# A change to a kernel

A Trainium2 kernel in raw Bass. Each change is traced through the code before it is run; then its result is given, and at the end why.

## The inputs

From the reference program:

~~~python
kernel_name = 'mk_recurrent_d1_jaxref_r8_d7aa6b'
~~~

The reference program's inputs, by name, type and shape:

~~~text
L0_attn_x: float32 [16, 512, 128]
L0_attn_conv_w: float32 [128, 1, 4]
L0_attn_conv_b: float32 [128]
L0_attn_W_r: float32 [128, 128]
L0_attn_b_r: float32 [128]
L0_attn_W_i: float32 [128, 128]
L0_attn_b_i: float32 [128]
L0_attn_log_a: float32 [128]
L0_attn_W_out: float32 [128, 128]
L0_attn_gamma: float32 [128]
L0_ffn_wqkv: float32 [2, 128, 1536]
L0_ffn_q_scale: float32 [2, 64]
L0_ffn_k_scale: float32 [2, 64]
L0_ffn_wo: float32 [2, 512, 128]
L0_ffn_ln_g: float32 [2, 128]
L0_ffn_ln_b: float32 [2, 128]
L0_ffn_w1: float32 [2, 128, 682]
L0_ffn_b1: float32 [2, 682]
L0_ffn_w2: float32 [2, 341, 128]
L0_ffn_b2: float32 [2, 128]
~~~

## The kernel

This version passes the check below. Parts that the changes do not touch are left out, as marked.

~~~python
from contextlib import ExitStack
import numpy as np
import concourse.bass as bass
from concourse import mybir
F32 = mybir.dt.float32
BF16 = mybir.dt.bfloat16
F32R = mybir.dt.float32r
ALU = mybir.AluOpType
ACT = mybir.ActivationFunctionType
AX = mybir.AxisListType.X
NB, L, D = 16, 512, 128
TPB = L // 128
NT = NB * TPB
DEPTH, HEADS, DH, WIN = 2, 8, 64, 64
INNER = HEADS * DH
HID = 341
CH = [(0, 128), (128, 128), (256, 85)]
# ... lines 18 to 20 left out
THREE = ((1, 0), (0, 1), (0, 0))
ATTN = "natural_log_exp_and_others"
def program(nc, d, out):
    ctx = ExitStack()
    with ctx:
        def sb(name, shape, dt=F32):
            return ctx.enter_context(nc.sbuf_tensor(name, shape, dt))
        def sem(name):
            return ctx.enter_context(nc.semaphore(name))
        X = sb("X", [128, NB * L])
        A = sb("A", [128, NB * L])
# ... lines 32 to 38 stand in the diff
        cols = sb("cols", [128, 32])
        gam = sb("gam", [128, 128])
        idf = sb("idf", [128, 128])
        idb = sb("idb", [128, 128], BF16)
        avg = sb("avg", [128, 128])
        mask = sb("mask", [128, 2, 128], BF16)
        cst = sb("cst", [128, 8])
        ab = sb("ab", [128, 16])
# ... lines 47 to 52 stand in the diff
        sums = sb("sums", [128, 16, 2])
        rr = sb("rr", [128, 16])
        nm = sb("nm", [128, 8])
        den = sb("den", [128, 8])
        rden = sb("rden", [128, 8])
        oT = sb("oT", [128, 4, L])
        h2, sq, rsd = (sb(n_, [128, L]) for n_ in ("h2", "sq", "rsd"))
        hsh = sb("hsh", [128, 2, L])
        side = sb("side", [128, 3, L])
        hT = sb("hT", [128, 2, 2, L], F32R)
        ps = ctx.enter_context(nc.psum_tensor("ps", [128, 8, 512], F32))
        def sp_(name, shape, dt=F32):
            return phase.enter_context(nc.sbuf_tensor(name, shape, dt))
        with ExitStack() as phase:
            t1, t2, t3, sqk = (sp_(n_, [128, 1024]) for n_ in ("t1", "t2", "t3", "sqk"))
            P, PT = (sp_(n_, [128, 8, 128]) for n_ in ("P", "PT"))
            qT = sp_("qT", [128, 4, 128])
# ... lines 70 to 79 stand in the diff
        ax, ez, u, dd, lnu, ru, half, nx, mx = (ab[:, i:i + 1] for i in range(9))
        hbr, hbi = ab[:, 9:10], ab[:, 10:11]
        tq = [t1, t3]
        xr = [side[:, 0, :], side[:, 1, :]]
        xnb = side[:, 2, :]
# ... lines 85 to 93 stand in the diff
        od = out.rearrange("b (t p) d -> b p t d", p=128)
        def lcol(l, j):
            return cols[:, 8 + 9 * l + j:9 + 9 * l + j]
        def seq(buf, b):
            return buf[:, b * L:(b + 1) * L]
        def tiles(buf):
            return buf.rearrange("p (t d) -> p t d", t=TPB)
        def heads(buf):
            return buf.rearrange("p (h e) -> p h e", e=DH)
# ... lines 103 to 111 stand in the diff
            sem(n_) for n_ in ("s_idf", "s_tab", "s_qks", "s_mask", "s_wts", "s_w1", "s_w2", "s_gam", "s_wq1", "s_hsh", "s_h2", "s_xa"))
        s_wq0 = [sem(f"s_wq0{c}") for c in range(3)]
        s_vlo = [sem(f"s_vlo{t}") for t in range(TPB)]
        s_vhi = [sem(f"s_vhi{t}") for t in range(TPB)]
        s_out = [sem("s_out0"), sem("s_out1")]
        s_qkv, s_vm, s_sim, s_tpq, s_tpk, s_tpp, s_av = (
            sem(n_) for n_ in ("s_qkv", "s_vm", "s_sim", "s_tpq", "s_tpk", "s_tpp", "s_av"))
        s_wo, s_mu, s_va, s_tx, s_mmo, s_ug, s_ua, s_y, s_gr, s_gi, s_te, s_b1 = (
            sem(n_) for n_ in ("s_wo", "s_mu", "s_va", "s_tx", "s_mmo", "s_ug", "s_ua", "s_y", "s_gr", "s_gi", "s_te", "s_b1"))
        s_sq, s_rr0, s_rr, s_PT, s_v, s_qk, s_o, s_e = (
            sem(n_) for n_ in ("s_sq", "s_rr0", "s_rr", "s_PT", "s_v", "s_qk", "s_o", "s_e"))
        s_x, s_sqh, s_rv, s_rs, s_ln0, s_ln, s_ez, s_lnu, s_whi, s_hnhi, s_gl, s_r, s_ti = (
            sem(n_) for n_ in ("s_x", "s_sqh", "s_rv", "s_rs", "s_ln0", "s_ln", "s_ez", "s_lnu", "s_whi",
                               "s_hnhi", "s_gl", "s_r", "s_ti"))
        s_dec, s_rt0, s_rt, s_osq, s_rms0, s_rms, s_s, s_th = (
            sem(n_) for n_ in ("s_dec", "s_rt0", "s_rt", "s_osq", "s_rms0", "s_rms", "s_s", "s_th"))
        s_cst, s_tabm, s_t2, s_ss0, s_ss, s_nm, s_rd, s_kt, s_wlo = (
            sem(n_) for n_ in ("s_cst", "s_tabm", "s_t2", "s_ss0", "s_ss", "s_nm", "s_rd", "s_kt", "s_wlo"))
        s_bn, s_st, s_dcy, s_dk, s_xadd, s_hc, s_hn, s_b1g, s_gh, s_oa = (
# ... lines 131 to 138 stand in the diff
            def ln_turn(b, bank):
                e.wait_ge(s_nrm, b + 1)
                for t in range(TPB):
                    k = e.transpose(ps[:, bank, t * 128:(t + 1) * 128], xnb[:, t * 128:(t + 1) * 128], idf[:])
                k.then_inc(s_tx, 1)
            def product(o, b, t, n):
                for j, (p, q) in enumerate(THREE):
                    k = mm(o, hT[:, b % 2, p, t * 128:(t + 1) * 128], wqkv[:, q, n * 512:(n + 1) * 512], j == 0, j == 2)
                return k
            def qk_proj(l, i):
# ... lines 149 to 154 left out
                if n:
                    e.wait_ge(s_t2, n)
                product(ps[:, 0, :], b, t, 0)
                product(ps[:, 1, :], b, t, 1).then_inc(s_qkv, 1)
            def v_proj(l, i):
                n = l * NT + i
                b, t = divmod(i, TPB)
                if i == 0:
                    e.wait_ge(s_wlo, 4 * l + 3)
                if i >= 4:
                    e.wait_ge(s_o, n - 3)
                elif i:
# ... lines 167 to 172 stand in the diff
                    e.wait_ge(s_xadd, 2 * (l * NB + b) + 2)
                elif (b := hit(i, 8)) is not None:
                    e.wait_ge(s_hc, l * NB + b + 1)
                elif (b := hit(i, 10)) is not None:
                    e.wait_ge(s_rv, l * NB + b + 1)
                elif l and (b := hit(i, 6)) is not None:
# ... lines 179 to 188 left out
            def turn_qk(l, i):
                n = l * NT + i
                c0 = tq[i % 2]
                e.wait_ge(s_tn, n + 1)
                if n > 1:
                    e.wait_ge(s_PT, n - 1)
                for c in range(4):
                    k = e.transpose(ps[:, 5, c * 128:(c + 1) * 128], c0[:, c * 128:(c + 1) * 128], idf[:])
                k.then_inc(s_tpq, 1)
                for c in range(4):
                    k = e.transpose(ps[:, 6, c * 128:(c + 1) * 128], c0[:, (4 + c) * 128:(5 + c) * 128], idf[:])
                k.then_inc(s_tpk, 1)
            def sims(l, i):
                n, t = l * NT + i, i % TPB
                e.wait_ge(s_qk, n + 1)
                e.wait_ge(s_kt, n + 1)
                if n == 0:
                    e.wait_ge(s_mask, 48)
                if n:
                    e.wait_ge(s_e, 2 * n)
                for hh, (p, _) in enumerate(HALF):
                    for w in range(2):
                        mm(ps[64 * w:64 * w + 64, 3 + hh, :].rearrange("p (c k) -> p c k", c=4), idb[p, p],
                           mask[p, min(t + w, 1), :].unsqueeze(1).to_broadcast([64, 4, 128]), True, False)
                for c in range(4):
                    for hh, (p, _) in enumerate(HALF):
                        for w in range(2):
                            k0 = (t % 2) * 128 + w * 64
                            k = mm(ps[64 * w:64 * w + 64, 3 + hh, c * 128:(c + 1) * 128], qT[p, c, 64 * w:64 * w + 64],
                                   kT[p, c, k0:k0 + 128], False, True)
                        if c == 3:
                            k.then_inc(s_sim, 1)
# ... lines 221 to 242 left out
            def proj(l, b, u, bank):
                for c in range(4):
                    k = mm(ps[:, bank, 0:256], wo[:, l, c, :], oT[:, c, u * 256:u * 256 + 256], c == 0, c == 3)
                k.then_inc(s_wo, 1)
            def mean(l, b, bank):
                e.wait_ge(s_h2, 32 * (l * NB + b + 1))
                mm(ps[:, bank, :], avg[:], h2[:]).then_inc(s_mu, 1)
            def var(l, b, bank):
                e.wait_ge(s_sqh, l * NB + b + 1)
# ... lines 252 to 261 stand in the diff
                a = seq(A, b)
# ... lines 263 to 294 stand in the diff
                    e.wait_ge(s_w2, 16 * (l + 1))
                if b:
                    e.wait_ge(s_xf, m)
                for j, (o, n) in enumerate(CH):
                    e.wait_ge(s_hxf, 3 * m + j + 1)
                    k = mm(ps[:, 6, :], w2[0:n, j, :], hxf[0:n, b % 2, j, :], j == 0, j == 2)
                k.then_inc(s_y, 1)
            def gates(b):
# ... lines 303 to 311 stand in the diff
                mm(ps[:, 7, :], wr[:, 0, :], cv[b % 2]).then_inc(s_gr, 1)
            def gates2(b):
                e.wait_ge(s_r, b + 1)
                mm(ps[:, 7, :], wr[:, 1, :], cv[b % 2]).then_inc(s_gi, 1)
            def end_turn(b):
                e.wait_ge(s_xf, NB + b + 1)
# ... lines 318 to 328 left out
            for l in range(DEPTH):
                if l:
                    e.wait_ge(s_ti, NB)
# ... lines 332 to 347 stand in the diff
                        side_free(l, i - 1)
                        ln_turn(b, 2)
# ... lines 350 to 359 stand in the diff
                        elif l == 0:
                            e.wait_ge(s_x, hit(i, -4) + 1)
                        elif hit(i, 10) is not None:
                            e.wait_ge(s_osq, hit(i, 6) + 1)
                    if (b := hit(i, 5)) is not None:
                        e.wait_ge(s_o, l * NT + 4 * b + 2)
                        if l == 0 and b == 0:
                            e.wait_ge(s_wts, 48)
                            e.wait_ge(s_x, 3)
# ... lines 369 to 373 left out
                        mean(l, b, 2)
                    if (b := hit(i, 10)) is not None:
# ... lines 376 to 404 stand in the diff
        def scalar(e):
            act = e.activation
            def ln_root(b):
                e.wait_ge(s_st, b + 1)
                act(rst[:], mv[:, :, 1], ACT.Ln, bias=eps_ln).then_inc(s_ln0, 1)
                e.wait_ge(s_ln0, b + 1)
                act(rst[:], rst[:], ACT.Exp, scale=-0.5).then_inc(s_ln, 1)
            def ln_keep(b, bank):
                e.wait_ge(s_tx, b + 1)
                act(seq(X, b), ps[:, bank, :], ACT.Copy).then_inc(s_x, 1)
            def rec_decay(b):
                act(seq(B, b), seq(B, b), ACT.Exp, scale=half, bias=half).then_inc(s_dec, 1)
# ... lines 417 to 423 stand in the diff
                e.wait_ge(s_oa, b + 1)
# ... lines 425 to 438 stand in the diff
                    k = act(a, a, ACT.Copy, scale=ro[:, b, t:t + 1])
                k.then_inc(s_s, 1)
            def log_var(l, b, bank):
                m = l * NB + b
                e.wait_ge(s_va, m + 1)
                act(rsd[:], ps[:, bank, :], ACT.Ln, bias=eps_ln).then_inc(s_rv, 1)
            def root_var(l, b):
                m = l * NB + b
                e.wait_ge(s_rv, m + 1)
                act(rsd[:], rsd[:], ACT.Exp, scale=-0.5).then_inc(s_rs, 1)
# ... lines 449 to 460 left out
            def norm_rt(l, i):
                n = l * NT + i
                e.wait_ge(s_ss, n + 1)
                if n:
                    e.wait_ge(s_tn, n)
                act(rr[:], ss[:], ACT.Ln, scale=65536.0).then_inc(s_rr0, 1)
                e.wait_ge(s_rr0, n + 1)
                act(rr[:], rr[:], ACT.Exp, scale=-0.5, bias=ln2x8).then_inc(s_rr, 1)
# ... lines 469 to 474 left out
            def exps(l, i, s):
# ... lines 476 to 481 left out
                for g in range(4 * s, 4 * s + 4):
                    k = act(P[:, g, :], ps[:, 3 + s, (g % 4) * 128:(g % 4 + 1) * 128], ACT.Exp,
                            bias=nm[:, g:g + 1], accum_out=den[:, g:g + 1])
# ... lines 485 to 496 left out
            def keep_q(l, i):
                n = l * NT + i
                e.wait_ge(s_tpq, n + 1)
                if n:
                    e.wait_ge(s_sim, 2 * n)
                act(qT[:], ps[:, 5, :].rearrange("p (c q) -> p c q", c=4), ACT.Copy).then_inc(s_qk, 1)
# ... lines 503 to 511 left out
            def split_hn(l, b):
                m = l * NB + b
                e.wait_ge(s_hn, m + 1)
                if b > 1:
                    e.wait_ge(s_ua, 3 * (m - 1))
                act(hnr[:, b % 2, 0, :], seq(B, b), ACT.Copy).then_inc(s_hnhi, 1)
# ... lines 518 to 525 left out
            def gates(b):
                e.wait_ge(s_gr, b + 1)
                e.wait_ge(s_hnlo, b + 1)
                act(seq(B, b), ps[:, 7, :], ACT.Tanh, scale=0.5, bias=hbr).then_inc(s_r, 1)
            def gates2(b):
                e.wait_ge(s_gi, b + 1)
                if b > 1:
                    e.wait_ge(s_xi, b - 1)
                act(ti[b % 2], ps[:, 7, :], ACT.Tanh, scale=0.5, bias=hbi).then_inc(s_ti, 1)
            def end_turn(b):
# ... lines 536 to 538 left out
                act(ge[b % 2], ps[:, 7, :], ACT.Tanh, scale=0.5).then_inc(s_th, 1)
# ... lines 540 to 553 stand in the diff
                for i in range(NT + 4):
                    if 0 <= i - 1 < NT:
# ... lines 556 to 562 stand in the diff
                    if (b := hit(i, 11)) is not None:
# ... lines 564 to 571 stand in the diff
                        if (b := hit(i, -4)) is not None:
                            ln_keep(b, 2)
                        if (b := hit(i, 10)) is not None:
                            square_hc(l, b)
# ... lines 576 to 609 stand in the diff
                    if b < NB:
                        for j in range(3):
                            gelu(l, b, j)
                    if l == 0 and 3 <= b < 6:
# ... lines 614 to 639 stand in the diff
            def ts(o, a, s1, s2, op0, op1):
                return e.tensor_scalar(o, a, s1, s2, op0, op1)
            def ts1(o, a, s1, op0):
                return e.tensor_scalar(o, a, s1, None, op0)
            def set_decay(part):
                if part == 0:
                    e.wait_ge(s_mask, 48)
                    ts1(nx, LA, -1.0, ALU.mult).then_inc(s_dk, 1)
# ... lines 648 to 668 left out
            def ln_stats(b):
                xb = tiles(xr[b % 2])
# ... lines 671 to 680 left out
            def split_wqkv(l, c, x):
                n = slice(c * 512, (c + 1) * 512)
                e.wait_ge(s_whi, 4 * l + c + 1)
                e.tensor_tensor(wqkv[:, 1, n], x, wqkv[:, 0, n].bitcast(F32), ALU.subtract).then_inc(s_wlo, 1)
# ... lines 685 to 693 left out
            def rotate(l, i, part):
# ... lines 695 to 714 left out
            def norm_sum(l, i):
                n = l * NT + i
                e.wait_ge(s_sq, n + 1)
                e.tensor_reduce(sums[:, :, 0], heads(sqk[:]), AX, ALU.add).then_inc(s_ss0, 1)
                e.wait_ge(s_ss0, n + 1)
                if n:
                    e.wait_ge(s_rr0, n)
                e.tensor_reduce(ss[:], sums[:], AX, ALU.max).then_inc(s_ss, 1)
            def row_max(l, i, s):
                n = l * NT + i
                S4 = ps[:, 3 + s, :].rearrange("p (g k) -> p g k", g=4)
                e.wait_ge(s_sim, 2 * n + s + 1)
                if n:
                    e.wait_ge(s_e, 2 * n - 1 + s)
                e.tensor_reduce(nm[:, 4 * s:4 * s + 4], S4, AX, ALU.max, negate=True).then_inc(s_nm, 1)
# ... lines 730 to 735 left out
            def keep_k(l, i):
                n, t = l * NT + i, i % TPB
                s0 = 64 + (t % 2) * 128
                e.wait_ge(s_tpk, n + 1)
                if i == 0:
                    e.wait_ge(s_zero, l + 1)
                if n:
                    e.wait_ge(s_sim, 2 * n)
                if t == 2:
                    e.wait_ge(s_kt, n)
                    e.tensor_copy(kT[:, :, 0:64], kT[:, :, 256:320])
                e.tensor_copy(kT[:, :, s0:s0 + 128], ps[:, 6, :].rearrange("p (c q) -> p c q", c=4)).then_inc(s_kt, 1)
# ... lines 748 to 754 left out
            def centre(l, b, bank):
                m = l * NB + b
                e.wait_ge(s_mu, m + 1)
                if m:
                    e.wait_ge(s_hn, m)
                e.tensor_tensor(sq[:], h2[:], ps[:, bank, :], ALU.subtract).then_inc(s_hc, 1)
            def scale_hc(l, b):
# ... lines 762 to 765 left out
                e.tensor_tensor(hn, sq[:], rsd[:], ALU.mult).then_inc(s_hn, 1)
            def bias1(l):
# ... lines 768 to 781 stand in the diff
                e.tensor_tensor_scan(a, r, a, 0.0, ALU.mult, ALU.add).then_inc(s_hs, 1)
            def rec_sum(b):
                e.wait_ge(s_osq, b + 1)
                e.tensor_reduce(ro[:, b, :], tiles(xnb), AX, ALU.add).then_inc(s_osum, 1)
            def rec_gamma(b, bank):
# ... lines 787 to 789 left out
                e.tensor_tensor(tiles(seq(A, b)), tiles(ps[:, bank, :]), gam[:].unsqueeze(1).to_broadcast([128, TPB, 128]),
                                ALU.mult).then_inc(s_oa, 1)
# ... lines 792 to 805 left out
            def conv(b):
                x, y = seq(A, b), cv[b % 2]
                if b > 1:
                    e.wait_ge(s_xi, b - 1)
                ts(y, x, cw[3], CB, ALU.mult, ALU.add).then_inc(s_cv, 1)
                for q, j in enumerate((2, 1, 0)):
                    e.wait_ge(s_cv, 4 * b + q + 1)
                    e.scalar_tensor_tensor(y[:, 3 - j:], x[:, :L - 3 + j], cw[j], y[:, 3 - j:], ALU.mult, ALU.add).then_inc(s_cv, 1)
            def gates2(b):
                e.wait_ge(s_ti, b + 1)
                e.scalar_tensor_tensor(seq(A, b), ti[b % 2], 1.0, cv[b % 2], ALU.add, ALU.mult).then_inc(s_xi, 1)
            def end_out(b):
                g = ge[b % 2]
                e.wait_ge(s_th, b + 1)
                e.scalar_tensor_tensor(g, g, 1.0, ps[:, 7, :], ALU.add, ALU.mult).then_inc(s_eg, 1)
                e.wait_ge(s_eg, b + 1)
                e.wait_ge(s_s, b + 1)
                e.tensor_tensor(g, g, seq(A, b), ALU.mult).then_inc(s_em, 1)
                e.wait_ge(s_em, b + 1)
                e.wait_ge(s_xin[b % 2], 16 * (NB // 2 + b // 2 + 1))
                e.tensor_tensor(g, g, xe[b % 2], ALU.add).then_inc(s_eo, 1)
            for i, v in enumerate((1.0, LN_EPS, RMS_EPS, 8 * LN2, -LN2)):
                e.memset(cst[:, i:i + 1], v)
            e.memset(sums[:, :, 1], 1e-24)
            e.memset(h2[64:128, 0:1], 0.0)
            e.memset(hsh[64:128, :, 0:1], 0.0).then_inc(s_cst, 1)
# ... lines 832 to 842 stand in the diff
                        invert(l, i - 3, 0)
# ... lines 844 to 849 left out
                            centre(l, b, 2)
# ... lines 851 to 860 stand in the diff
                        if (b := hit(i, 12)) is not None:
# ... lines 862 to 864 left out
                    else:
                        if (b := hit(i, 8)) is not None:
                            rec_sum(b)
                        if (b := hit(i, 9)) is not None:
# ... lines 869 to 924 stand in the diff
                        scale_hc(l, NB - 1)
                    if l and 0 <= b - 2 < NB:
                        end_out(b - 2)
        def gpsimd(e):
            def tt(o, a, b_, op):
                return e.tensor_tensor(o, a, b_, op)
            def add_qk(l, i):
                n = l * NT + i
                r1 = tq[i % 2]
                e.wait_ge(s_t2, n + 1)
                tt(r1[:], r1[:], t2[:], ALU.add).then_inc(s_add, 1)
            def scale_qk(l, i):
                n = l * NT + i
                v = heads(tq[i % 2])
                e.wait_ge(s_add, n + 1)
                e.wait_ge(s_rr, n + 1)
                tt(v, v, rr[:].unsqueeze(2).to_broadcast([128, 16, DH]), ALU.mult).then_inc(s_tn, 1)
            def normalise(l, i, s):
# ... lines 943 to 945 left out
                tt(P[:, g, :], P[:, g, :], rden[:, g].unsqueeze(2).to_broadcast([128, 4, 128]), ALU.mult).then_inc(s_pn, 1)
# ... lines 947 to 957 stand in the diff
                e.wait_ge(s_hsh, 32 * (m + 1))
                if m > 1:
                    e.wait_ge(s_vm, 4 * m - 4)
                e.tensor_scalar(hT[:, b % 2, 0, :], hsh[:, b % 2, :], 1.0, 0.0, ALU.mult, ALU.add).then_inc(s_hi, 1)
            def shift_lo(l, b):
                m = l * NB + b
                e.wait_ge(s_hi, m + 1)
                tt(hT[:, b % 2, 1, :], hsh[:, b % 2, :], hT[:, b % 2, 0, :].bitcast(F32), ALU.subtract).then_inc(s_h, 1)
            def rec_a2(b):
                w, r = wk[b % 2], seq(B, b)
                e.wait_ge(s_dec, b + 1)
                if b == 0:
                    e.wait_ge(s_hxf, 3 * NB)
                elif b > 1:
                    e.wait_ge(s_in, b - 1)
                tt(w, r, r, ALU.mult).then_inc(s_a2, 1)
            def rec_input(b):
                a = seq(A, b)
                e.wait_ge(s_rt, b + 1)
                tt(a, a, wk[b % 2], ALU.mult).then_inc(s_in, 1)
            def split_hn(l, b):
# ... lines 979 to 994 stand in the diff
                    if l and (b := hit(i, 2)) is not None:
# ... lines 996 to 998 left out
                    if l == 0:
                        if (b := hit(i, -5)) is not None and b > 1:
                            ln_apply(b)
                        if (b := hit(i, -3)) is not None:
                            shift_hi(l, b)
                            shift_lo(l, b)
# ... lines 1005 to 1020 stand in the diff
                        split_hn(l, b + 1)
# ... lines 1022 to 1024 left out
        def sync(e):
            def load_x(b, buf, k):
                e.dma_start(tiles(buf), xd[b]).then_inc(s_xin[k], 16)
            def load_tables(l, qs):
                qv = qs.rearrange("p (i s e) -> p i s e", i=2, s=2)
                e.dma_start(tabl[:], d["tab"]).then_inc(s_tab, 16)
                for i, n in enumerate(("q_scale", "k_scale")):
                    e.dma_start(qv[:, i, 0, :], d[n][l].partition_broadcast(128)).then_inc(s_qks, 16)
# ... lines 1033 to 1039 stand in the diff
                e.dma_start(o[0:64, :], x[0:64, :]).then_inc(landed, 16)
                e.dma_start(o[64:128, 1:L], x[64:128, 0:L - 1]).then_inc(landed, 16)
            def shift_h(l, b):
                m = l * NB + b
                if l == 0:
                    e.wait_ge(s_x, b + 1)
                else:
                    e.wait_ge(s_xf, b + 1)
# ... lines 1048 to 1092 left out
            for l in range(DEPTH):
                for i in range(NT + 4):
# ... lines 1095 to 1100 left out
                    if l == 0 and (b := hit(i, -4)) is not None and 1 < b < NB - 2:
                        e.wait_ge(s_nrm, b + 1)
                        load_x(b + 2, xr[b % 2], b % 2)
                shift_h2(l, NB - 1)
                if l == 0:
                    e.wait_ge(s_wo, 2 * NB)
                    for c in range(3):
                        if c:
                            e.wait_ge(s_wlo, 4 + c)
# ... lines 1110 to 1118 stand in the diff
                    e.wait_ge(s_wo, 4 * NB)
                    for b in range(2):
# ... lines 1121 to 1144 left out
def constants():
# ... lines 1146 to 1153 left out
    scale = np.power(base[None, :].astype(np.float64), power[:, None].astype(np.float64))
    scale = np.concatenate([scale, scale], -1)
# ... lines 1156 to 1163 left out
    first = ok & (k >= 64)
# ... lines 1165 to 1200 left out
~~~

## The check

Each version is built for the chip and then run in the instruction-level simulator with its race detector on. The run must end, and the outputs must be finite and agree with the reference within bounds. A version can fail by a data race, a semaphore race, a deadlock, NaN or inf, wrong values, a read of memory that it has not written, or a refusal by the build. The simulator fills memory that was never written with NaN and refuses most reads of bytes that still belong to an earlier tile. The race detector takes semaphore waits and drains, with what follows from them, as order. Queue order serves between TensorE's matmuls and transposes, except in the row-tile case below; on another engine it does not order a compute instruction's write after an earlier compute instruction's read, whatever the distance. It also counts as data races, when nothing orders them, two engines on one PSUM bank and 32-partition quadrant, reads included; two matmuls from different row tiles of one tiling mode into one bank and quadrant; and two Pool instructions in which different Q7 cores both read or both write the same 16 partitions, the cores being counted from each operand's start partition. A wait on an engine's compute instruction covers its earlier compute instructions. Most reads of SBUF or PSUM bytes last written under another tensor's name are refused, padding included.

## Change 1, to the kernel above

~~~diff
--- before.py
+++ after.py
@@ -32,7 +32,7 @@
         B = sb("B", [128, NB * L])
         wqkv = sb("wqkv", [128, 2, 3 * INNER], F32R)
         wo = sb("wo", [128, DEPTH, 4, 128])
-        w1 = sb("w1", [128, 2 * HID])
+        w1r = sb("w1r", [128, 2, 2 * HID], F32R)
         w2 = sb("w2", [128, 3, 128])
         wr = sb("wr", [128, 3, 128])
         tabl = sb("tabl", [128, 2, TPB, 2, DH])
@@ -47,6 +47,7 @@
         st = sb("st", [128, 4, 6])
         mv = sb("mv", [128, TPB, 2])
         rst = sb("rst", [128, TPB])
+        nmr = sb("nmr", [128, TPB])
         ro = sb("ro", [128, NB, TPB])
         b1g = sb("b1g", [128, 2, 3])
         ss = sb("ss", [128, 16])
@@ -70,10 +71,10 @@
             kT = sp_("kT", [128, 4, 64 + 256])
             Vn, Vs = (sp_(n_, [128, TPB, INNER]) for n_ in ("Vn", "Vs"))
         with ExitStack() as phase:
-            w1r = sp_("w1r", [128, 2, 2 * HID], F32R)
+            sp_("kept", [128, 2048])
             hnr = sp_("hnr", [128, 2, 2, L], F32R)
-            room = sp_("room", [128, 4096 - 4 * HID - 4 * L])
             hxf = sp_("hxf", [128, 2, 3, L])
+            room = sp_("room", [128, L])
         CB, BR, BI, LA = (cols[:, i:i + 1] for i in range(4))
         cw = [cols[:, 4 + j:5 + j] for j in range(4)]
         one, eps_ln, eps_rms, ln2x8, mln2 = (cst[:, i:i + 1] for i in range(5))
@@ -85,9 +86,11 @@
         wk = [side[:, 0, :], side[:, 1, :]]
         wraw = B[:, 0:3 * INNER]
         qs0, qs1 = B[:, 2048:2304], oT[:, 2, 0:256]
-        gl = [side[:, 0, :], side[:, 1, :], room[:, 0:L]]
+        gl = [side[:, 0, :], side[:, 1, :], room[:]]
         ti = [oT[:, 0, :], oT[:, 1, :]]
-        cv = [oT[:, 3, :], side[:, 2, :]]
+        cv = [side[:, 2, :], oT[:, 3, :]]
+        w1 = sb("w1x",[128, 300])
+        w1 = A[:, 0:2*HID]
         xe = [oT[:, 0, :], oT[:, 1, :]]
         ge = [oT[:, 2, :], oT[:, 3, :]]
         xd = d["x"].rearrange("b (t p) d -> b p t d", p=128)
@@ -103,9 +106,9 @@
         def hit(i, first):
             b, r = divmod(i - first, 4)
             return b if r == 0 and 0 <= b < NB else None
-        def due(i, first):
+        def due(i, first, start):
             b = hit(i, first)
-            return ([0] if i == 0 and first < 0 else []) + ([] if b is None else [b])
+            return ([0] if i == start else []) + ([b] if b else [])
         HALF = (slice(0, 64), 0), (slice(64, 128), 1)
         s_xin = [sem("s_xin0"), sem("s_xin1")]
         s_idf, s_tab, s_qks, s_mask, s_wts, s_w1, s_w2, s_gam, s_wq1, s_hsh, s_h2, s_xa = (
@@ -131,8 +134,8 @@
             sem(n_) for n_ in ("s_bn", "s_st", "s_dcy", "s_dk", "s_xadd", "s_hc", "s_hn", "s_b1g", "s_gh", "s_oa"))
         s_hxf, s_xf, s_cv, s_xi, s_a2n, s_hs, s_osum, s_eg, s_em, s_eo = (
             sem(n_) for n_ in ("s_hxf", "s_xf", "s_cv", "s_xi", "s_a2n", "s_hs", "s_osum", "s_eg", "s_em", "s_eo"))
-        s_zero, s_nrm, s_add, s_tn, s_pn, s_hi, s_h, s_hnlo, s_a2, s_in = (
-            sem(n_) for n_ in ("s_zero", "s_nrm", "s_add", "s_tn", "s_pn", "s_hi", "s_h", "s_hnlo", "s_a2", "s_in"))
+        s_zero, s_nmr, s_nrm, s_add, s_tn, s_pn, s_hi, s_h, s_hnlo, s_a2, s_in = (
+            sem(n_) for n_ in ("s_zero", "s_nmr", "s_nrm", "s_add", "s_tn", "s_pn", "s_hi", "s_h", "s_hnlo", "s_a2", "s_in"))
         def tensor(e):
             def mm(o, lhsT, rhs, start=True, stop=True):
                 return e.matmul(o, lhsT, rhs, start=start, stop=stop, skip_group_check=True)
@@ -167,6 +170,8 @@
                     e.wait_ge(s_v, n)
                 product(ps[:, 7, :], b, t, 2).then_inc(s_vm, 1)
             def side_free(l, i):
+                if i in (3, 4):
+                    e.wait_ge(s_b1g, l + 1)
                 if (b := hit(i, 5)) is not None:
                     e.wait_ge(s_xadd, 2 * (l * NB + b) + 1)
                 elif (b := hit(i, 7)) is not None:
@@ -252,10 +257,13 @@
                 mm(ps[:, bank, :], avg[:], rsd[:]).then_inc(s_va, 1)
             def bias1(l):
                 e.wait_ge(s_w1, 16 * (l + 1))
-                e.wait_ge(s_t2, (l + 1) * NT)
+                if l:
+                    e.wait_ge(s_hxf, 3 * NB)
+                else:
+                    e.wait_ge(s_x, 2)
                 for h in range(2):
                     for j, (o, n) in enumerate(CH):
-                        k = mm(ps[0:n, 1, 3 * h + j:3 * h + j + 1], w1[:, h * HID + o:h * HID + o + n], lcol(l, 1))
+                        k = mm(ps[0:n, 2, 3 * h + j:3 * h + j + 1], w1[:, h * HID + o:h * HID + o + n], lcol(l, 1))
                 k.then_inc(s_b1, 1)
             def rec_out(b, bank):
                 e.wait_ge(s_hs, b + 1)
@@ -263,32 +271,35 @@
                 for t in range(TPB):
                     k = mm(ps[:, bank, t * 128:(t + 1) * 128], a[:, t * 128:(t + 1) * 128], wr[:, 2, :])
                 k.then_inc(s_mmo, 1)
+            def three(l, b, bank, o, n):
+                for c, (p, q) in enumerate(THREE):
+                    k = mm(ps[0:n, bank, :], w1r[:, q, o:o + n], hnr[:, b % 2, p, :], c == 0, c == 2)
+                return k
+            def up_gate(l, b, j):
+                m, (o, n) = l * NB + b, CH[j]
+                if b:
+                    e.wait_ge(s_gl, 3 * (m - 1) + j + 1)
+                elif j < 2:
+                    e.wait_ge(s_e, 2 * (l + 1) * NT - 1 + j)
+                else:
+                    e.wait_ge(s_PT, (l + 1) * NT)
+                three(l, b, 3 + j, HID + o, n).then_inc(s_ug, 1)
+            def up_in(l, b, j):
+                m, (o, n) = l * NB + b, CH[j]
+                if b:
+                    e.wait_ge(s_hxf, 3 * (m - 1) + j + 1)
+                elif j == 0:
+                    e.wait_ge(s_wlo, 4 * (l + 1))
+                    e.wait_ge(s_hnlo, m + 1)
+                    e.wait_ge(s_t2, (l + 1) * NT)
+                elif j == 2:
+                    e.wait_ge(s_xadd, 2 * (l + 1) * NB)
+                three(l, b, j, o, n).then_inc(s_ua, 1)
             def up(l, b):
-                m = l * NB + b
-                if b == 0:
-                    e.wait_ge(s_wlo, 4 * (l + 1))
-                e.wait_ge(s_hnlo, m + 1)
-                def three(bank, o, n):
-                    for c, (p, q) in enumerate(THREE):
-                        k = mm(ps[0:n, bank, :], w1r[:, q, o:o + n], hnr[:, b % 2, p, :], c == 0, c == 2)
-                    return k
-                for j, (o, n) in enumerate(CH):
-                    if b:
-                        e.wait_ge(s_gl, 3 * (m - 1) + j + 1)
-                    elif j < 2:
-                        e.wait_ge(s_e, 2 * (l + 1) * NT - 1 + j)
-                    else:
-                        e.wait_ge(s_PT, (l + 1) * NT)
-                    three(3 + j, HID + o, n).then_inc(s_ug, 1)
-                    if b:
-                        e.wait_ge(s_hxf, 3 * (m - 1) + j + 1)
-                    elif j == 0:
-                        e.wait_ge(s_t2, (l + 1) * NT)
-                    elif j == 1:
-                        e.wait_ge(s_b1g, l + 1)
-                    else:
-                        e.wait_ge(s_xadd, 2 * (l + 1) * NB)
-                    three(j, o, n).then_inc(s_ua, 1)
+                e.wait_ge(s_hnlo, l * NB + b + 1)
+                for j in range(3):
+                    up_gate(l, b, j)
+                    up_in(l, b, j)
             def down(l, b):
                 m = l * NB + b
                 if b == 0:
@@ -303,9 +314,9 @@
                 e.wait_ge(s_cv, 4 * (b + 1))
                 if b == 0:
                     e.wait_ge(s_o, NT)
-                elif b == 1:
+                elif b == 2:
                     e.wait_ge(s_hc, NB)
-                elif b == 2:
+                elif b == 3:
                     e.wait_ge(s_rv, NB)
                 else:
                     e.wait_ge(s_ti, b)
@@ -332,16 +343,12 @@
                 for i in range(NT + 4):
                     if 0 < i < NT:
                         qk_proj(l, i)
-                    if l and i == 2:
-                        e.wait_ge(s_xf, NB)
-                        e.wait_ge(s_gl, 3 * NB)
-                        e.wait_ge(s_hxf, 3 * NB)
                     extra = False
                     if l and (b := hit(i, 6)) is not None:
                         side_free(l, i - 1)
                         rec_out(b, 2)
                         extra = True
-                    if 0 <= i - 2 < NT:
+                    if 0 < i - 2 < NT:
                         turn_qk(l, i - 2)
                     if l == 0 and (b := hit(i, -4)) is not None:
                         e.wait_ge(s_x, b)
@@ -350,10 +357,20 @@
                         extra = True
                     if 0 <= i - 4 < NT:
                         attend(l, i - 4)
-                    if 0 <= i - 2 < NT:
+                    if 0 < i - 2 < NT:
                         sims(l, i - 2)
+                    if i == NT + 2:
+                        up_in(l, 0, 0)
+                        up_in(l, 0, 1)
                     if 0 <= i - 3 < NT:
                         turn_p(l, i - 3)
+                    if i == NT + 2:
+                        up_gate(l, 0, 0)
+                        up_gate(l, 0, 1)
+                    if i == NT + 3:
+                        up_gate(l, 0, 2)
+                    if i == 2:
+                        bias1(l)
                     if i >= 5:
                         if not extra:
                             side_free(l, i - 1)
@@ -376,29 +393,34 @@
                         var(l, b, 2)
                     if i < NT:
                         v_proj(l, i)
-                    if i == NT + 3:
-                        bias1(l)
+                    if i == 1:
+                        if l:
+                            e.wait_ge(s_xf, NB)
+                            e.wait_ge(s_gl, 3 * NB)
+                            e.wait_ge(s_hxf, 3 * NB)
+                        turn_qk(l, 0)
+                        sims(l, 0)
                 for b in range(NB + 3):
-                    if b < NB:
+                    if 0 < b < NB:
                         up(l, b)
-                    if l == 0 and b == NB:
-                        e.wait_ge(s_hxf, 3 * NB)
+                    if l == 0 and b < NB:
+                        gates(b)
+                    if b == 0:
+                        up_in(l, 0, 2)
+                    if l == 0 and b == NB - 1:
+                        e.wait_ge(s_hxf, 3 * NB - 1)
                         qk_proj(1, 0)
                     if 0 <= b - 1 < NB:
-                        if l == 0 and b != 3:
-                            gates(b - 1)
                         down(l, b - 1)
-                        if l == 0 and b == 3:
-                            gates(b - 1)
-                        if l == 0:
-                            gates2(b - 1)
+                    if l == 0 and b < NB:
+                        gates2(b)
                     if b == 1:
                         if l == 0:
-                            e.wait_ge(s_ti, 1)
+                            e.wait_ge(s_ti, 2)
                         mean(l, NB - 1, 7)
                     if b == 2:
                         if l == 0:
-                            e.wait_ge(s_ti, 2)
+                            e.wait_ge(s_ti, 3)
                         var(l, NB - 1, 7)
                     if l and 0 <= b - 2 < NB:
                         end_turn(b - 2)
@@ -417,7 +439,7 @@
             def rec_root2(b):
                 w = wk[b % 2]
                 e.wait_ge(s_a2n, b + 1)
-                act(w, w, ACT.Ln, bias=one).then_inc(s_rt0, 1)
+                act(w, w, ACT.Ln, scale=-1.0, bias=one).then_inc(s_rt0, 1)
                 e.wait_ge(s_rt0, b + 1)
                 act(w, w, ACT.Exp, scale=0.5, bias=mln2).then_inc(s_rt, 1)
             def rec_square(b, bank):
@@ -425,14 +447,13 @@
                 if b:
                     e.wait_ge(s_osum, b)
                 act(xnb, ps[:, bank, :], ACT.Square).then_inc(s_osq, 1)
-            def rec_rms(part):
-                s = ro[:, 0:NB - 1, :] if part == 0 else ro[:, NB - 1, :]
-                e.wait_ge(s_osum, NB - 1 + part)
-                act(s, s, ACT.Ln, scale=1.0 / D, bias=eps_rms).then_inc(s_rms0, 1)
-                e.wait_ge(s_rms0, part + 1)
-                act(s, s, ACT.Exp, scale=-0.5).then_inc(s_rms, 1)
+            def rec_rms():
+                e.wait_ge(s_osum, NB)
+                act(ro[:], ro[:], ACT.Ln, scale=1.0 / D, bias=eps_rms).then_inc(s_rms0, 1)
+                e.wait_ge(s_rms0, 1)
+                act(ro[:], ro[:], ACT.Exp, scale=-0.5).then_inc(s_rms, 1)
             def rec_scale(b):
-                e.wait_ge(s_rms, 1 if b < NB - 1 else 2)
+                e.wait_ge(s_rms, 1)
                 e.wait_ge(s_oa, b + 1)
                 for t in range(TPB):
                     a = A[:, b * L + t * 128:b * L + (t + 1) * 128]
@@ -540,14 +561,13 @@
             e.preload_act_table_set(ATTN)
             e.wait_ge(s_cst, 1)
             ln_root(0)
-            for c in range(2):
+            for c in range(3):
+                if c == 2:
+                    ln_keep(0, 2)
                 e.wait_ge(s_wq0[c], 16)
                 act(wqkv[:, 0, c * 512:(c + 1) * 512], wraw[:, c * 512:(c + 1) * 512], ACT.Copy).then_inc(s_whi, 1)
-            ln_keep(0, 2)
             ln_root(1)
             square(0, 0)
-            e.wait_ge(s_wq0[2], 16)
-            act(wqkv[:, 0, 1024:1536], wraw[:, 1024:1536], ACT.Copy).then_inc(s_whi, 1)
             for l in range(DEPTH):
                 if l:
                     e.preload_act_table_set(ATTN)
@@ -556,7 +576,7 @@
                         keep_v(l, i - 1)
                     if 0 <= i - 3 < NT:
                         exps(l, i - 3, 1)
-                    if 0 <= i - 2 < NT:
+                    if 0 < i - 2 < NT:
                         keep_q(l, i - 2)
                     if 0 < i < NT:
                         square(l, i)
@@ -564,8 +584,10 @@
                         log_var(l, b, 2)
                     if 0 <= i - 4 < NT:
                         keep_o(l, i - 4)
-                    if 0 <= i - 1 < NT:
+                    if 0 < i - 1 < NT:
                         norm_rt(l, i - 1)
+                    if i == 0:
+                        norm_rt(l, 0)
                     if l == 0:
                         if (b := hit(i, 11)) is not None:
                             root_var(l, b)
@@ -576,34 +598,39 @@
                         if (b := hit(i, -6)) is not None and b > 1:
                             ln_root(b)
                     else:
-                        for b in due(i, -4):
+                        for b in due(i, -4, 0):
                             rec_decay(b)
                         if (b := hit(i, 12)) is not None:
                             root_var(l, b)
-                        if (b := hit(i, 1)) is not None:
+                        for b in due(i, 1, 2):
                             rec_root2(b)
                         if (b := hit(i, 9)) is not None:
                             square_hc(l, b)
                         if (b := hit(i, 6)) is not None:
                             rec_square(b, 2)
+                    if i == 1:
+                        keep_q(l, 0)
+                    if i == 3:
+                        e.wait_ge(s_w1, 16 * (l + 1))
+                        if l == 0:
+                            e.wait_ge(s_mask, 48)
+                        act(w1r[:, 0, :], w1, ACT.Copy, scale=lcol(l, 0)).then_inc(s_whi, 1)
+                    if i == NT + 1:
+                        e.wait_ge(s_tpk, (l + 1) * NT)
+                        split_hn(l, 0)
                     if 0 <= i - 3 < NT:
                         keep_p(l, i - 3)
                     if 0 <= i - 2 < NT:
                         exps(l, i - 2, 0)
-                    if l == 0 and i == 0:
+                    if l == 0 and i == 9:
                         e.wait_ge(s_dcy, 1)
                         act(ez, ax, ACT.Exp, scale=-1.0).then_inc(s_ez, 1)
-                    if l == 0 and i == 1:
+                    if l == 0 and i == 10:
                         e.wait_ge(s_dcy, 2)
                         act(lnu, u, ACT.Ln).then_inc(s_lnu, 1)
-                    if i == NT + 2:
-                        e.wait_ge(s_tpk, (l + 1) * NT)
-                        split_hn(l, 0)
-                        e.wait_ge(s_w1, 16 * (l + 1))
-                        act(w1r[:, 0, :], w1[:], ACT.Copy, scale=lcol(l, 0)).then_inc(s_whi, 1)
                 if l:
                     root_var(l, NB - 2)
-                    rec_rms(0)
+                    rec_rms()
                 for b in range(NB + 3):
                     if b + 1 < NB:
                         split_hn(l, b + 1)
@@ -614,26 +641,20 @@
                         c = b - 3
                         e.wait_ge(s_wq1, 16 * (c + 1))
                         act(wqkv[:, 0, c * 512:(c + 1) * 512], oT[:, 2, :], ACT.Copy).then_inc(s_whi, 1)
-                    if 0 <= b - 1 < NB:
-                        if l == 0 and b != 3:
-                            gates(b - 1)
-                        if l == 0 and b == NB:
+                    if l == 0 and b < NB:
+                        gates(b)
+                        if b == NB - 1:
                             e.wait_ge(s_ua, 3 * NB)
-                            e.wait_ge(s_hxf, 3 * NB)
                             square(1, 0)
-                        if l == 0 and b == 3:
-                            gates(b - 1)
-                        if l == 0:
-                            gates2(b - 1)
+                        gates2(b)
                     if l and b < NB:
                         rec_scale(b)
                     if b == 1:
                         square_hc(l, NB - 1)
                     if b == 2:
+                        e.preload_act_table_set(ATTN)
                         log_var(l, NB - 1, 7)
                         root_var(l, NB - 1)
-                        if l:
-                            rec_rms(1)
                     if l and 0 <= b - 2 < NB:
                         end_turn(b - 2)
         def vector(e):
@@ -768,14 +789,14 @@
                 e.wait_ge(s_b1, l + 1)
                 if l == 0:
                     e.wait_ge(s_mask, 48)
-                b1s = ps[:, 1, 0:6].rearrange("p (h j) -> p h j", h=2)
+                b1s = ps[:, 2, 0:6].rearrange("p (h j) -> p h j", h=2)
                 given = cols[:, 8 + 9 * l + 3:8 + 9 * l + 9].rearrange("p (h j) -> p h j", h=2)
                 e.tensor_tensor(b1g[:, :, 0:2], b1s[:, :, 0:2], given[:, :, 0:2], ALU.add)
                 e.tensor_tensor(b1g[0:85, :, 2:3], b1s[0:85, :, 2:3], given[0:85, :, 2:3], ALU.add).then_inc(s_b1g, 1)
             def rec_root(b):
                 w = wk[b % 2]
                 e.wait_ge(s_a2, b + 1)
-                ts(w, w, 1.0, -1.0, ALU.min, ALU.mult).then_inc(s_a2n, 1)
+                e.tensor_tensor(w, w, one.to_broadcast([128, L]), ALU.min).then_inc(s_a2n, 1)
             def rec_scan(b):
                 a, r = seq(A, b), seq(B, b)
                 e.wait_ge(s_in, b + 1)
@@ -832,11 +853,11 @@
             ln_stats(0)
             for c in range(2):
                 split_wqkv(0, c, wraw[:, c * 512:(c + 1) * 512])
+            split_wqkv(0, 2, wraw[:, 1024:1536])
             set_tables(0, qs0)
             ln_stats(1)
             for p in range(3):
                 rotate(0, 0, p)
-            split_wqkv(0, 2, wraw[:, 1024:1536])
             for l in range(DEPTH):
                 for i in range(NT + 4):
                     if 0 <= i - 3 < NT:
@@ -851,10 +872,14 @@
                     else:
                         if (b := hit(i, 13)) is not None:
                             scale_hc(l, b)
-                        for b in due(i, -2):
+                        for b in due(i, -2, 2):
                             rec_root(b)
-                    if 0 <= i - 2 < NT:
+                    if 0 < i - 2 < NT:
                         keep_k(l, i - 2)
+                    if i == 1:
+                        keep_k(l, 0)
+                    if i == 3:
+                        bias1(l)
                     if 0 <= i - 3 < NT:
                         invert(l, i - 3, 1)
                     if l == 0:
@@ -869,56 +894,58 @@
                             centre(l, b, 2)
                         if (b := hit(i, 6)) is not None:
                             rec_gamma(b, 2)
-                        if (b := hit(i, 3)) is not None:
+                        for b in due(i, 3, 4):
                             rec_scan(b)
                     if 0 < i < NT:
                         rotate(l, i, 0)
                         rotate(l, i, 1)
-                    if 0 <= i - 2 < NT:
+                    if 0 < i - 2 < NT:
                         row_max(l, i - 2, 0)
                     if 0 < i < NT:
                         rotate(l, i, 2)
-                    if 0 <= i - 2 < NT:
+                    if 0 < i - 2 < NT:
                         row_max(l, i - 2, 1)
                     if l and (b := hit(i, 5)) is not None:
                         proj_add(l, b, 0, 2)
-                    if i < NT:
+                    if i < NT and (i or not l):
                         norm_sum(l, i)
-                    if l == 0 and i < 3:
-                        set_decay(i)
-                    if i == NT + 2:
+                    if i == 1:
+                        row_max(l, 0, 0)
+                        row_max(l, 0, 1)
+                    if l == 0 and 9 <= i < 12:
+                        set_decay(i - 9)
+                    if i == 4:
                         e.wait_ge(s_whi, 4 * l + 4)
-                        e.scalar_tensor_tensor(w1r[:, 1, :], w1[:], lcol(l, 0), w1r[:, 0, :].bitcast(F32),
+                        e.scalar_tensor_tensor(w1r[:, 1, :], w1, lcol(l, 0), w1r[:, 0, :].bitcast(F32),
                                                ALU.mult, ALU.subtract).then_inc(s_wlo, 1)
+                    if l == 0 and i == NT:
+                        e.wait_ge(s_tx, NB)
+                        conv(0)
+                    if l and i == NT + 3:
+                        rec_sum(NB - 1)
                 if l == 0:
                     e.wait_ge(s_gam, 16)
                     ts1(gam[:], gam[:], 0.5, ALU.mult).then_inc(s_gh, 1)
                 proj_add(l, NB - 1, 1, 2)
-                bias1(l)
                 scale_hc(l, NB - 2)
                 for b in range(NB + 3):
                     if b < NB:
                         for j in range(3):
                             hidden(l, b, j)
-                        if l == 0 and b:
-                            conv(b)
+                        if l == 0 and b == NB - 1:
+                            for p in range(3):
+                                rotate(1, 0, p)
+                            norm_sum(1, 0)
+                        if l == 0 and b + 1 < NB:
+                            conv(b + 1)
                     if l == 0 and 3 <= b < 6:
                         split_wqkv(1, b - 3, oT[:, 2, :])
                     if l == 0 and b == 6:
                         set_tables(1, qs1)
                     if 0 <= b - 1 < NB:
-                        if l == 0 and b == NB:
-                            e.wait_ge(s_ua, 3 * NB)
-                            for p in range(3):
-                                rotate(1, 0, p)
                         down_add(l, b - 1)
-                        if l == 0:
-                            gates2(b - 1)
-                    if b == 0:
-                        if l:
-                            rec_sum(NB - 1)
-                        else:
-                            conv(0)
+                    if l == 0 and b < NB:
+                        gates2(b)
                     if b == 1:
                         centre(l, NB - 1, 7)
                     if b == 2:
@@ -947,11 +974,13 @@
             def ln_apply(b):
                 xb = tiles(xr[b % 2])
                 e.wait_ge(s_ln, b + 1)
+                e.scalar_tensor_tensor(nmr[:], mv[:, :, 0], -1.0, rst[:], ALU.mult, ALU.mult).then_inc(s_nmr, 1)
+                e.wait_ge(s_nmr, b + 1)
                 if b:
                     e.wait_ge(s_tx, b)
                 for t in range(TPB):
-                    k = e.tensor_scalar(xnb[:, t * 128:(t + 1) * 128], xb[:, t, :], mv[:, t, 0:1], rst[:, t:t + 1],
-                                        ALU.subtract, ALU.mult)
+                    k = e.tensor_scalar(xnb[:, t * 128:(t + 1) * 128], xb[:, t, :], rst[:, t:t + 1], nmr[:, t:t + 1],
+                                        ALU.mult, ALU.add)
                 k.then_inc(s_nrm, 1)
             def shift_hi(l, b):
                 m = l * NB + b
@@ -979,16 +1008,16 @@
                 m = l * NB + b
                 e.wait_ge(s_hnhi, m + 1)
                 tt(hnr[:, b % 2, 1, :], seq(B, b), hnr[:, b % 2, 0, :].bitcast(F32), ALU.subtract).then_inc(s_hnlo, 1)
-            ln_apply(0)
-            ln_apply(1)
-            for l in range(DEPTH):
-                if l:
-                    e.wait_ge(s_y, NB)
+            def no_tile():
                 e.memset(kT[:, :, 0:64], 0.0)
                 e.memset(Vs[0:64, 0, :], 0.0).then_inc(s_zero, 1)
+            for l in range(DEPTH):
                 if l == 0:
+                    no_tile()
+                    ln_apply(0)
                     shift_hi(0, 0)
                     shift_lo(0, 0)
+                    ln_apply(1)
                 for i in range(NT + 4):
                     if 0 <= i - 3 < NT:
                         normalise(l, i - 3, 0)
@@ -1005,16 +1034,20 @@
                     else:
                         if (b := hit(i, -4)) is not None:
                             shift_hi(l, b)
-                        for b in due(i, -3):
+                        if (b := hit(i, -3)) is not None and b > 1:
                             rec_a2(b)
                         if (b := hit(i, -1)) is not None:
                             shift_lo(l, b)
                     if 0 <= i - 1 < NT:
                         scale_qk(l, i - 1)
+                    if l and i == 1:
+                        e.wait_ge(s_y, NB)
+                        no_tile()
+                        rec_a2(0)
+                        rec_a2(1)
                     if i < NT:
                         add_qk(l, i)
-                    if i == NT + 2:
-                        e.wait_ge(s_hnhi, l * NB + 1)
+                    if i == NT + 1:
                         split_hn(l, 0)
                 for b in range(NB + 3):
                     if b + 1 < NB:
@@ -1033,7 +1066,7 @@
                     e.dma_start(qv[:, i, 1, 0:32], d[n][l, 32:64].partition_broadcast(128)).then_inc(s_qks, 16)
                     e.dma_start(qv[:, i, 1, 32:64], d[n][l, 0:32].partition_broadcast(128)).then_inc(s_qks, 16)
             def load_w1(l):
-                e.dma_start(w1[:], d["w1"][:, l, :]).then_inc(s_w1, 16)
+                e.dma_start(w1, d["w1"][:, l, :]).then_inc(s_w1, 16)
             def load_w2(l):
                 e.dma_start(w2[:], d["w2"][:, l]).then_inc(s_w2, 16)
             def shift_rows(o, x, landed):
@@ -1110,9 +1143,10 @@
                         e.dma_start(oT[:, 2, :], d["wqkv"][:, 1, c * 512:(c + 1) * 512]).then_inc(s_wq1, 16)
                     e.wait_ge(s_wlo, 7)
                     load_tables(1, qs1)
-                    load_w1(1)
                     for b in range(2):
                         shift_h(1, b)
+                    e.wait_ge(s_ua, 3 * NB)
+                    load_w1(1)
                     e.wait_ge(s_y, NB)
                     load_w2(1)
                 else:
~~~

### Trace

1. The diff, hunk by hunk.
 - `w1` (682 columns) gives way to a persistent `w1r` [128, 2, 682]. `nmr` is added.
 - Phase 2 becomes `kept` (2048 columns), `hnr`, `hxf`, `room`.
 - `gl[2]` becomes `room[:]` and `cv` is swapped. `w1 = sb("w1x",[128, 300])` is rebound at once to `A[:, 0:2*HID]`.
 - `due` gets a start trip. `s_nmr` is new.
 - PE: `side_free` waits `s_b1g`; `bias1` moves to bank 2 at i=2. `up` is split, with its b=0 parts except `up_in(l, 0, 2)` moved into the attention tail. `gates` runs one trip earlier; tile 0 is turned at i=1.
 - ACT: `rec_root2` takes scale=-1 and `rec_rms` becomes one part. `w1r` is made at i=3, the decay steps move to i=9 and 10, and a table preload is added.
 - DVE: `bias1` at i=3, the `w1r` low part at i=4, `conv(0)` at i=NT, `rotate(1,0)` at b=NB-1, `rec_root` as a min.
 - Pool: `ln_apply` through `nmr`, `no_tile`, `rec_a2(0)` and `rec_a2(1)` at i=1.
 - Sync: `load_w1(1)` goes after `s_ua` 3*NB.

2. Space in bytes per partition.
 - X, A and B take 98304, wqkv 12288, wo 4096, w1r 5456, w2 and wr 3072, tabl 4096. That makes 127312.
 - cols to ab add 2528 and the small statistics tiles 792, giving 130632.
 - oT 8192, h2/sq/rsd 6144, hsh 4096, side 6144 and hT 8192 give 163400.
 - Phase 1 holds 4096+2048+512+1280+4096 = 12032 floats, 48128 bytes, for a peak of 211528.
 - The limit is about 208 KiB, or about 212,800. `w1x` (1200 bytes) is allocated after the phases have been left. Even on top of the peak it gives 212728, which is below the limit. The sum closes narrowly, and `w1x` is never accessed.

3. Phase 2 layout. `kept` covers t1 and t2 (2048 floats), and `hnr` (2048) covers t3 and sqk. `square(1, 0)` writes sqk after `e.wait_ge(s_ua, 3 * NB)`, by which time all `up_in` reads of `hnr` are done. `rotate(1,0)` runs before that wait. Tile 0 uses `tq[0]` = t1, with t2; its full body is left out, so nothing more is claimed.

4. Could `cv[0] = side[:, 2, :]` collide with `xnb`, the same bytes? `conv(0)` at i=64 first does `e.wait_ge(s_tx, NB)`, and the last transpose of `xnb` posts the 16th `s_tx`. The wait closes it.

5. `nmr`. Pool writes nmr = -mean*rst, waits `s_nmr` b+1, then computes x*rst + nmr, which equals (x-mean)*rst. The sign is right. `rec_root` now gives min(w,1), and `rec_root2` uses Ln(1 - w), where the old form negated w first. The values are the same.

6. `bias1` on bank 2, layer 0. PE writes at i=2 after `s_x` 2, so ACT has copied bank 2 twice. The next bank 2 user is `ln_turn` at i=4, after `side_free(l, 3)`, which now waits `s_b1g` l+1. DVE posts that at its i=3 and needs only `s_b1`, which PE already gave. No cycle and no overlap are found here.

7. `w1` in layer 0. The view is A columns 0 to 681: all of `seq(A,0)` (0..511) and 170 columns of `seq(A,1)`. PE reads it at i=2, ACT at i=3, DVE at i=4. The printed recurrent users of A, `conv` and `gates2`, come at i=64 and later. The line that first fills A in layer 0 is left out; the earliest `proj_add` is at i=5 or later, after the DVE read at i=4. No printed line contradicts layer 0.

8. What does A hold when `load_w1(1)` is issued? `gates2(b)` on DVE does `e.scalar_tensor_tensor(seq(A, b), ti[b % 2], 1.0, cv[b % 2], ALU.add, ALU.mult).then_inc(s_xi, 1)` in the layer 0 MLP loop. That is the gated recurrent input. Trips 0 and 1 fill columns 0..511 and 512..1023.
 - Sync then runs `e.wait_ge(s_ua, 3 * NB)`, i.e. 48, and `load_w1(1)`: `e.dma_start(w1, d["w1"][:, l, :])`. By `s_ua` 48, trips 0 and 1 of `gates2` are behind DVE's `hidden` instructions for b=14, on which PE's last `up` waited. The two writes are therefore ordered, and the DMA lands on finished, live values.

9. Who reads those values next? Pool, in layer 1: `rec_input(0)` does `e.wait_ge(s_rt, b + 1)` and `tt(a, a, wk[b % 2], ALU.mult)` with `a = seq(A, 0)`. `rec_scan(0)`, at DVE's i=4, waits `s_in` 1. No printed line rewrites `seq(A,0)` with gate values between the DMA and this read, and the scan needs them. If the DMA has landed, the input is the weights of w1. If not, the product is overwritten by them.

10. Is the DMA at least ordered with `rec_input(0)`? The chain to `s_rt` 1 is Pool `rec_a2(0)` at i=1 (`s_dec` 1, `s_hxf` 48, `s_y` 16), DVE `rec_root(0)` at i=2, then ACT `rec_root2(0)` at i=2 (`due(i, 1, 2)`).
 - The layer 1 waits on `s_w1` 32 are PE `bias1(1)` at i=2, issued after `qk_proj(1, 2)` and, in that trip, before `v_proj(1, 2)`, and ACT at i=3.
 - ACT at i=2 precedes its own i=3 wait. What ACT takes from PE in that trip before `rec_root2` is `keep_v(1,1)` and `square(1,2)`, whose PE work precedes `bias1`.
 - `s_hxf` and `s_y` come from the MLP and say nothing of this transfer. The Trainium skill's DMA page states that data is known to have landed only when the transfer's full semaphore increment arrives. Nothing in the printed chain carries `s_w1` 32 to Pool, so the DMA write to A columns 0..511 and Pool's read and write of them are unordered.

11. The same bytes, other readers. PE `bias1(1)` reads `w1[:, h * HID + o:...]` at i=2. The call site of `rec_input` lies in the omitted lines after `if l and (b := hit(i, 2)) is not None:`, which fits trip 2. Its wait `s_rt` 1 includes no signal after `bias1`, so that read also races Pool's write. ACT's `w1r[:, 0, :]` at i=3 follows `norm_rt(1,2)`, which waits `s_tn` 66, i.e. Pool's trip 2. It can then be ordered after `rec_input(0)` and read product values in place of weights. Every completion order gives wrong numbers as well.

12. Remaining places. In `rec_rms`, `rec_sum(NB - 1)` moved to DVE i=NT+3 and posts the 16th `s_osum` before ACT's single wait. `no_tile` in layer 1 follows `s_y` 16. `keep_k(1,0)` waits `s_zero` 2 at i=1, and Pool issues `no_tile` in that trip after `scale_qk(1,0)`, which does not depend on it. No cycle appears.

13. Weighing. The build should fit, and layer 0 looks orderly. The fault lies in the alias of `w1` onto `A`: at the layer change the transfer overwrites the gated input of sequences 0 and 1, with no order against Pool's `rec_input(0)`. Wrong values would follow too, but the unordered access is met during the run, before any comparison. The forecast is a data race.

Verdict before the run: it fails with a data race (chance of passing: 3 in 100).

### Result

The version was refused by the build.

~~~text
ValueError: I-22161: Engine Pool is invalid for TensorScalarPtr instruction. Must be DVE. A scalar_tensor_tensor runs only on the Vector engine (DVE), and the compiler refuses the program. Use nc.vector.scalar_tensor_tensor
  line 1173, in program: @block.gpsimd
  line 1175, in _: gpsimd(e)
  line 1017, in gpsimd: ln_apply(0)
  line 977, in ln_apply: e.scalar_tensor_tensor(nmr[:], mv[:, :, 0], -1.0, rst[:], ALU.mult, ALU.mult).then_inc(s_nmr, 1)
~~~

## Trying a fix

The build refuses `e.scalar_tensor_tensor(nmr[:], mv[:, :, 0], -1.0, rst[:], ALU.mult, ALU.mult)`: inside `gpsimd` the name `e` is Pool, and the message allows this instruction on DVE only. Line 977 is that call, reached from `ln_apply(0)` at line 1017. Change 1 added it. The trace checked its sign in step 5, but not its engine. The repair has to give the same normalised value with instructions that Pool already runs. The factor -1.0 is the only reason for the third operand. A Pool `tt` can store mean*rst, and `tensor_scalar` can then form x*rst - nmr. This keeps `nmr`, `s_nmr` and the engine; moving the product to DVE would need new ordering. The other printed `scalar_tensor_tensor` calls stand in `vector`, so none of them needs mending.

~~~diff
--- before.py
+++ after.py
@@ -975,5 +975,5 @@
                 xb = tiles(xr[b % 2])
                 e.wait_ge(s_ln, b + 1)
-                e.scalar_tensor_tensor(nmr[:], mv[:, :, 0], -1.0, rst[:], ALU.mult, ALU.mult).then_inc(s_nmr, 1)
+                tt(nmr[:], mv[:, :, 0], rst[:], ALU.mult).then_inc(s_nmr, 1)
                 e.wait_ge(s_nmr, b + 1)
                 if b:
@@ -981,5 +981,5 @@
                 for t in range(TPB):
                     k = e.tensor_scalar(xnb[:, t * 128:(t + 1) * 128], xb[:, t, :], rst[:, t:t + 1], nmr[:, t:t + 1],
-                                        ALU.mult, ALU.add)
+                                        ALU.mult, ALU.subtract)
                 k.then_inc(s_nrm, 1)
             def shift_hi(l, b):
~~~

Both patched instructions are kinds that Pool already runs, and mean*rst subtracted equals -mean*rst added, so the refusal goes. The semaphore counts and the space stay the same. The refusal hid the alias of `w1` onto `A[:, 0:2*HID]`, which this patch leaves: `load_w1(1)` still lands on the gated input of sequences 0 and 1, unordered with `rec_input(0)`. A data race is the likely result. Chance of passing: 4 in 100.

The patched version failed with a data race.

~~~text
RaceCondition: Single-core race (core 0)
WRITE(A) without proper synchronization with prior op WRITE(A) that updates s_xa to 16, but this WRITE only waited on s_xa >= 0. Both are SDMA packets (numbered per (queue, engine) ring, over the whole run, in the order their producers registered them): prior is packets on HWDGE queue of SP (qSPDynamicHW) engines 0,1,2,3,4,5,6,7,8,9,10,11,12,13,14,15 (#15 on engine 0); current is packets on HWDGE queue of SP (qSPDynamicHW) engines 0,1,2,3,4,5,6,7,8,9,10,11,12,13,14,15 (#22 on engine 0): same ring (engine 0), but no packet from #15 up to (not including) #22 carries DMB or WB, and a bit on the l [cut]
[cut]
~~~

### A second try, on top of the first

The first fault is gone, and the alias of `w1` onto `A` that it hid now shows. The message, cut at its end, reports two unordered DMA writes of `A` on SP's queue. The prior one (#15 on engine 0) brings `s_xa` to 16; the current one (#22) waited only for `s_xa` >= 0. The current one is likely `load_w1(0)`, landing on A columns 0 to 681. So layer 0, which step 7 cleared, is faulty too, beside layer 1 in steps 8 to 11. A wait would not keep live A data. `w1` needs 682 free columns until DVE's trip 4. `oT` columns 0 to 681 serve from `gates2(15)` (`s_xi` 16) until `keep_o(l, 0)`. ACT must therefore await `s_wlo`, and the low part must precede `norm_sum(l, 4)`, whose `s_rr0` comes after `keep_o`.

~~~diff
--- before.py
+++ after.py
@@ -90,6 +90,5 @@
         ti = [oT[:, 0, :], oT[:, 1, :]]
         cv = [side[:, 2, :], oT[:, 3, :]]
-        w1 = sb("w1x",[128, 300])
-        w1 = A[:, 0:2*HID]
+        w1 = oT[:].rearrange("p c q -> p (c q)")[:, 0:2 * HID]
         xe = [oT[:, 0, :], oT[:, 1, :]]
         ge = [oT[:, 2, :], oT[:, 3, :]]
@@ -584,4 +583,6 @@
                         log_var(l, b, 2)
                     if 0 <= i - 4 < NT:
+                        if i == 4:
+                            e.wait_ge(s_wlo, 4 * (l + 1))
                         keep_o(l, i - 4)
                     if 0 < i - 1 < NT:
@@ -881,4 +882,8 @@
                     if i == 3:
                         bias1(l)
+                    if i == 4:
+                        e.wait_ge(s_whi, 4 * l + 4)
+                        e.scalar_tensor_tensor(w1r[:, 1, :], w1, lcol(l, 0), w1r[:, 0, :].bitcast(F32),
+                                               ALU.mult, ALU.subtract).then_inc(s_wlo, 1)
                     if 0 <= i - 3 < NT:
                         invert(l, i - 3, 1)
@@ -915,8 +920,4 @@
                     if l == 0 and 9 <= i < 12:
                         set_decay(i - 9)
-                    if i == 4:
-                        e.wait_ge(s_whi, 4 * l + 4)
-                        e.scalar_tensor_tensor(w1r[:, 1, :], w1, lcol(l, 0), w1r[:, 0, :].bitcast(F32),
-                                               ALU.mult, ALU.subtract).then_inc(s_wlo, 1)
                     if l == 0 and i == NT:
                         e.wait_ge(s_tx, NB)
@@ -1146,5 +1147,5 @@
                     for b in range(2):
                         shift_h(1, b)
-                    e.wait_ge(s_ua, 3 * NB)
+                    e.wait_ge(s_xi, NB)
                     load_w1(1)
                     e.wait_ge(s_y, NB)
~~~

`A` keeps its own data, and no second allocation is made. `s_xi` 16 follows the last use of `ti`; `s_wlo` 4 and 8 follow all three readers of `w1` before `keep_o` overwrites it. The moved DVE block needs `s_whi` from ACT's trip 3, so no cycle is seen. The risks are a left-out early use of `oT`, the merged view, and further faults of this large change that the first race hid. Chance of passing: 57 in 100.

The patched version passed the check.

The run confirms that the two patches together pass; the patched version was not run on a chip. Together they cure both faults. No run tested the layer 1 part alone, and the free `oT` in layer 0 was a guess at left-out lines. "A wait would not keep live A data" holds for layer 1; in layer 0 order might have served. `w1` on `A` is given up, and so is `keep_o(l, 0)` overlapping DVE's low part. DVE could also form `nmr`.

## Why change 1 failed

What decides the build's refusal is the message's own rule: a `scalar_tensor_tensor` runs only on the Vector engine. Before the change, `ln_apply` used `tensor_scalar` alone, with [128, 1] pointer scalars, so pointer scalars as such are not what is refused.

The second fault rests on another rule: within one ring, a DMA's write is not ordered after an earlier DMA's write, and nothing is ordered across engines. Two DMA writes of the same bytes are therefore not ordered by sharing the queue; a wait on the first one's full count, either directly or through other waits that follow from it, orders them. The cut message names neither call. That the later write is `load_w1(0)` is inferred from the alias, and the passing run, in which `w1` is off `A`, agrees with it. Before the change `w1` was a tensor of its own, so its transfer could not meet a write of `A`.

On a chip. The build refuses this version, so no program exists and nothing reaches a chip.

The trace in hindsight. Step 5 checked the sign and the wait of `nmr` and never asked whether Pool may run the instruction. The printed code gave reason to ask: `conv`, `gates2` and `end_out` issue `e.scalar_tensor_tensor` from `vector(e)`, while the printed `gpsimd(e)` lines of the passing kernel use only `tensor_tensor`, `tensor_scalar` and `memset`. That is a warning; the ban itself is in the message. Step 13's "The build should fit" rested on space alone.

The race that step 13 forecast was met once the refusal was gone, but not where it was placed. Step 7 looked for the first filler of `A` in a later `proj_add`; the run shows a DMA that writes `A` and posts `s_xa`. Step 13's "layer 0 looks orderly" therefore does not hold. Steps 8 to 11 are supported by `gates2` and `rec_input`, but no run tested the layer 1 conflict by itself. The patched version takes the weights off `A` in both layers.

Two smaller statements do not hold as written. Step 3 says that `rotate(1,0)` runs before the wait on `s_ua` 3*NB, but that wait stands on ACT and `rotate` on DVE, and PE issues `qk_proj(1, 0)`, whose product `rotate` works on, only after the last `up_in`. Step 6 says that DVE's `bias1` needs only `s_b1`, but in layer 0 it also waits `s_mask` 48, a wait that PE has already passed in `sims(0, 0)`. Neither bears on the result.

To carry over. When a change adds an instruction to the Pool body, check first that this kind of instruction is allowed on Pool, before its arithmetic and waits. A `scalar_tensor_tensor` there is refused by the build. When a change lays one buffer over another, look for every writer of the bytes, DMAs included, in each layer; a left-out writer leaves the question open.
